# A change to a kernel

A Trainium2 kernel in raw Bass. Each change is traced through the code before it is run; then its result is given, and at the end why.

## The inputs

From the reference program:

~~~python
kernel_name = 'mk_audio_tower_d1_tok_audfeat768_r4_b19ad9'
~~~

The reference program's inputs, by name, type and shape:

~~~text
x: float32 [32, 125, 192]
L0_tok_w: float32 [192, 1]
L0_tok_b: float32 [1]
L0_attn_w_qkv: float32 [576, 192]
L0_attn_b_qkv: float32 [576]
L0_attn_w_proj: float32 [192, 192]
L0_attn_b_proj: float32 [192]
L0_attn_sw_qkv: float32 [576]
L0_attn_sw_proj: float32 [192]
L0_attn_s_a1: float32 [1]
L0_attn_s_attn: float32 [1]
L0_attn_s_a2: float32 [1]
L0_attn_s_a3: float32 [1]
L0_ffn_scale: float32 [192]
L0_ffn_gate_w: float32 [16, 192]
L0_ffn_gate_b: float32 [16]
L0_ffn_w1: float32 [16, 192, 384]
L0_ffn_b1: float32 [16, 384]
L0_ffn_w2: float32 [16, 192, 192]
L0_ffn_b2: float32 [16, 192]
~~~

## The kernel

This version passes the check below. Parts that the changes do not touch are left out, as marked.

~~~python
from contextlib import ExitStack
import numpy as np
import concourse.bass as bass
from concourse import mybir
ALU = mybir.AluOpType
ACT = mybir.ActivationFunctionType
AX = mybir.AxisListType.X
F32 = mybir.dt.float32
F16 = mybir.dt.float16
BF16 = mybir.dt.bfloat16
I8 = mybir.dt.int8
I16 = mybir.dt.int16
I32 = mybir.dt.int32
U16 = mybir.dt.uint16
B, N, C = 32, 125, 192
KEEP = 88
H, DH = 12, 16
E, FF = 16, 192
T = B * KEEP
TT = T // 128
NQ = B // 4
NT = 3 * NQ
MAIN = 96
# ... lines 24 to 33 stand in the diff
RATIO_M = float(np.float32((4.0 / 3.0) * (1.0 - 2.0 ** -9) * (1.0 + 2.0 ** -20))) * 2.0 ** 112
def audio_tower(nc, x, tok_w, tok_b, w_qkv, b_qkv, w_proj, b_proj, sw_qkv, sw_proj, s_a1, s_attn,
                s_a2, s_a3, ffn_scale, gate_w, gate_b, w1, b1, w2, b2, out):
    ctx = ExitStack()
    with ctx:
# ... lines 39 to 42 left out
        def sem(name):
            return ctx.enter_context(nc.semaphore(name))
        out_rows = out.rearrange("b n c -> (b n) c")
        base_dram = nc.dram_tensor("base_rows", (T, C), F32, kind="Internal").ap()
        arena = sb("arena", [128, B * C], F32)
        used = [0]
        def carve(shape, dt, size):
            count = int(np.prod(shape)) * size
            words = (count + 3) // 4
            view = arena[:, used[0]:used[0] + words].bitcast(dt) if dt != F32 else arena[:, used[0]:used[0] + words]
            used[0] += words
            if len(shape) == 2:
                return view.rearrange("p (a b) -> p a b", a=shape[0])
            if len(shape) == 3:
                return view.rearrange("p (a b c) -> p a b c", a=shape[0], b=shape[1])
            return view
# ... lines 59 to 70 left out
        w1s = sb("w1s", [128, 4, E, 2 * FF], F16)
        w2s = sb("w2s", [128, 4, E, C], F16)
        tT = sb("tT", [128, 3, T], F16)
        tE = sb("tE", [128, T], F16)
        fwT = sb("fwT", [MAIN, T], F16)
# ... lines 76 to 100 left out
        idh = sb("idh", [128, 128], F16)
# ... lines 102 to 127 left out
        b2s = sb("b2s", [MAIN, C], F16)
        stage_in = [stage, tT[:, :, :].rearrange("p a b -> p (a b)").bitcast(F32)[:, 0:3072].rearrange("p (e x) -> p e x", e=2)]
        w_nat = tE[0:MAIN, :].bitcast(F32)[:, 0:6 * C].rearrange("p (j c) -> p j c", j=6)
        wp_nat = fwT[:, :].bitcast(F32)[:, 0:2 * C].rearrange("p (j c) -> p j c", j=2)
        w_i8 = fwT[:, :].bitcast(I8)[:, 1536:1536 + 6 * C].rearrange("p (j c) -> p j c", j=6)
        wp_i8 = fwT[:, :].bitcast(I8)[:, 2688:2688 + 2 * C].rearrange("p (j c) -> p j c", j=2)
        w_wide = pTs[0:MAIN, :, :].rearrange("p a b -> p (a b)").bitcast(F16).rearrange("p (j c) -> p j c", j=6)
        wp_wide = S_w[0:MAIN, :, :].rearrange("p a b -> p (a b)").bitcast(BF16)[:, 0:768].rearrange("p (j h d) -> p j h d", j=2, h=H)
        junk = [buf[0:N, :, :].rearrange("p a b -> p (a b)")[:, C * i:C * i + C] for buf in (S_sq, S_e) for i in range(5)]
        diag = [buf[0:N, :, :].rearrange("p a b -> p (a b)").bitcast(F32)[:, 0:4 * N].rearrange("p (b n) -> p b n", b=4)
                for buf in (S_g, S_rho, S_rb, S_ratio)]
# ... lines 139 to 152 stand in the diff
        tw = pTs[:, :, :].rearrange("p a b -> p (a b)")[:, 0:3 * 2 * C].bitcast(F16).rearrange("p (i c) -> p i c", i=3)
        used[0] = 0
        based = [carve([3, C], F32, 4) for _ in range(2)]
        flat = stage[:, :, :].rearrange("p a b -> p (a b)")
        offs = [0]
        def cut(width):
            offs[0] += TT * width
            return flat[:, offs[0] - TT * width:offs[0]].rearrange("p (t w) -> p t w", t=TT)
        gates, marked = cut(E + 8), cut(E + 8)
        best, keep4 = cut(8), cut(8)
        fw, fw2, fwq = cut(E), cut(E), cut(E)
# ... lines 164 to 167 left out
        pS = pb("pS", [128, 4, 512], F32)
        pP = pb("pP", [128, 2, 1024], BF16)
        pO = pb("pO", [128, 512], F32)
        pX = pb("pX", [128, 512], F32)
# ... lines 172 to 174 left out
        xsel_ps = [pS[:, 2 * i:2 * i + 2, :].rearrange("p b (t c) -> p (b t) c", t=2)[:, 0:3, 0:C] for i in range(2)]
        bc_ps = [pO[:, 0:4 * N].rearrange("p (b n) -> p b n", b=4), pX[:, 0:4 * N].rearrange("p (b n) -> p b n", b=4)]
        wT_ps = [pP[:, i, :].bitcast(F16) for i in range(2)]
        wpT_ps = pS[:, 3, :].bitcast(BF16)[:, 0:HC * C].rearrange("p (c n) -> p c n", c=HC)
        xT_ps = pX[:, 0:C].bitcast(F16).rearrange("p (k n) -> p k n", k=3)
        v_ps = pX[0:MAIN, 0:2 * C].rearrange("p (b c) -> p b c", b=2)
        first_ps = [pX] + [pS[:, j, :] for j in range(4)] + [pO]
        v_first = [bank[0:MAIN, 0:2 * C].rearrange("p (b c) -> p b c", b=2) for bank in (pX, pS[:, 0, :])]
# ... lines 183 to 191 stand in the diff
            norm1 high1 low1 pool_steps xT_tail xr_filled xr_drained qk_cast v_8 v_cast
            scores_ready u_ready max_ready w_ready g_ready rho_ready pow_ready sq_ready e_ready
            sum_ready sum1_ready ln_ready y_ready ratio_ready rb_ready p_ready pT_ready pTs_ready o_ready
            o8_ready oq_ready proj_ready pr_a pr_b resid stats2
            dve_chain root2 var2 ssq2 base_ready base_saved norm2 scaled2 high2 low2 tT_filled tT_drained te_copied coeffs
# ... lines 197 to 209 stand in the diff
            return kf[:, col:col + 1]
        def low_halves(eng, pairs, full, done):
            eng.tensor_tensor(pairs[:, :, C:256], full[:, :, CA:C], pairs[:, :, CA:C], ALU.subtract).then_inc(done, 1)
            eng.tensor_tensor(pairs[:, :, 256:384], full[:, :, 0:CA], pairs[:, :, 0:CA], ALU.subtract).then_inc(done, 1)
        def tile_slots(eng, slot):
            for st in range(3):
                slot(st, st, st // 3)
            with eng.Fori(0, 2) as i:
                for st in range(3, 9):
# ... lines 219 to 232 stand in the diff
            def small(dst, src):
                sp.dma_start(dst, src, allow_slow_non_contiguous=True).then_inc(s["small_loaded"], 16)
            sp.dma_start(wtok[:, :], tok_w.rearrange("c o -> o c").partition_broadcast(N) if False else
                         tok_w.rearrange("c o -> (o c)").partition_broadcast(N)).then_inc(s["tok_loaded"], 16)
            for g in range(4):
                sp.dma_start(x_in[:, 8 * g:8 * g + 8, :],
# ... lines 239 to 241 left out
            sp.dma_start(w_nat, w_qkv.rearrange("(j p) c -> p j c", p=MAIN)).then_inc(s["nat_loaded"], 16)
            sp.dma_start(wp_nat, w_proj.rearrange("(j p) c -> p j c", p=MAIN)).then_inc(s["nat_loaded"], 16)
# ... lines 244 to 250 left out
            sp.wait_ge(s["pads_zeroed"], 2)
# ... lines 252 to 255 left out
            sp.wait_ge(s["extra_zero"], 1)
            gT = gate_w.rearrange("e c -> c e")
            for dst, src in ((extra[:, 0:E], gT[0:CA]), (extra[0:CB, E:2 * E], gT[CA:C]),
# ... lines 259 to 263 left out
                sp.dma_start(dst, src, allow_slow_non_contiguous=True).then_inc(s["extra_loaded"], 16)
            def load_pair(r, e):
                st, two = stage_in[r], bass.ds(e, 2)
                loads = [(st[:, :, 0:384], w1[two, 0:CA, :]), (st[:, :, 768:960], w2[two, 0:CA, :])]
                for p in (0, 64):
                    loads += [(st[p:p + CB, :, 384:768], w1[two, CA:C, :]), (st[p:p + CB, :, 960:1152], w2[two, CA:C, :])]
                for dst, src in loads:
                    sp.dma_start(dst, src.rearrange("e k f -> k e f")).then_inc(stage_loaded[r], 16)
                for p in (64, 96):
                    sp.dma_start(st[p:p + 1, :, 1152:1536], b1[two, :].unsqueeze(0)).then_inc(stage_loaded[r], 16)
            sp.wait_ge(s["zeroed"], 7)
            for r in range(2):
# ... lines 276 to 282 stand in the diff
                sp.wait_ge(s["base_ready"], 3 * (q + 1))
                row = 4 * KEEP * q
                sp.dma_start(base_dram[row:row + 3 * KEEP].rearrange("(i p) c -> p i c", p=KEEP),
                             based[r][0:KEEP, :, :]).then_inc(base_saved[r], 16)
                row += 3 * KEEP
                sp.dma_start(base_dram[row:row + 64].rearrange("(i p) c -> p i c", p=TAIL),
                             based[r][MAIN:128, 0:2, :]).then_inc(base_saved[r], 16)
                sp.dma_start(base_dram[row + 64:row + KEEP],
# ... lines 291 to 312 stand in the diff
            pool.memset(qkB[:, :], 0.0).then_inc(s["pads_zeroed"], 1)
            pool.memset(extra[:, :], 0.0).then_inc(s["extra_zero"], 1)
            for t in (idf, idh, idb):
# ... lines 316 to 326 left out
            for t in (WA, WD, stage[:, :, 1152:1536], stage_in[1][:, :, 1152:1536], vq[0], vq[1], wp_wide):
                pool.memset(t[tuple([slice(None)] * len(t.shape))], 0.0).then_inc(s["zeroed"], 1)
            def low_extra():
                pool.wait_ge(s["extra_high"], 4)
                for done, (dst, a, b) in enumerate(((gws[:, 1, :], extra[:, 0:E], gws[:, 0, :]),
                                                    (gws[0:CB, 3, :], extra[0:CB, E:2 * E], gws[0:CB, 2, :]),
                                                    (gws[96:128, 3, :], extra[96:128, 2 * E:3 * E], gws[96:128, 3, :]),
# ... lines 334 to 349 stand in the diff
                for j in range(4):
                    b = 4 * g + j
                    pool.wait_ge(s["ranked"], b + 1)
# ... lines 353 to 373 left out
            def settled():
                pool.sem_inc(s["pool_steps"], 1)
# ... lines 376 to 391 left out
            def slot(st, n, q):
                i, rn = st % 3, (st // 3 + 1) % 2
                if 2 <= st <= NT + 1:
                    pool.wait_ge(s["o8_ready"], n - 1)
                    if st >= 3:
                        pool.wait_ge(s["proj_ready"], n - 2)
                    settled()
                    pool.tensor_copy(oq[:, :], o8[:, :]).then_inc(s["oq_ready"], 1)
                if st == 22:
                    pool.wait_ge(s["nat8"], 8)
                    pool.wait_ge(s["oq_ready"], n - 1)
                    pool.memset(tE[64:128, :], 0.0).then_inc(s["te_ones"], 1)
                    for m, p in enumerate((64, 96)):
                        pool.wait_ge(s["te_ones"], m + 1)
# ... lines 406 to 413 stand in the diff
                    if i == 2:
                        cast_v(q + 1, rn, 0)
                        cast_v(q + 1, rn, 1)
                if i == 2 and st // 3 + 2 < NQ:
                    low_x(q + 2)
            tile_slots(pool, slot)
            for q in range(NQ):
                pool.wait_ge(s["scaled2"], q + 1)
                pool.wait_ge(s["high2"], q + 1)
                low_halves(pool, tw, ts_, s["low2"])
            pool.wait_ge(s["te_ones"], 3)
# ... lines 425 to 430 stand in the diff
            act.wait_ge(s["nat8"], 8)
            act.activation(w_wide[:, :, 0:C], w_i8, ACT.Copy).then_inc(s["nat_wide"], 1)
            act.activation(w_wide[:, :, C:256], w_i8[:, :, CA:C], ACT.Copy).then_inc(s["nat_wide"], 1)
            for j in range(2):
                act.activation(wp_wide[:, j, :, 0:DH], wp_i8[:, j, :].rearrange("p (h d) -> p h d", d=DH),
                               ACT.Copy).then_inc(s["nat_wide"], 1)
            act.wait_ge(s["wt_ps"], 3)
            for dst, src in ((WA, wT_ps[0]), (WD, wT_ps[1])):
                act.activation(dst[:, 0:768].rearrange("p (g d) -> p g d", d=32)[:, :, 0:DH],
                               src[:, 0:2 * C].rearrange("p (g d) -> p g d", d=DH), ACT.Copy).then_inc(s["wt_done"], 1)
                act.activation(dst[:, 768:768 + C], src[:, 2 * C:3 * C], ACT.Copy).then_inc(s["wt_done"], 1)
            act.activation(WpT[:, :, :], wpT_ps, ACT.Copy).then_inc(s["wt_done"], 1)
            def high_extra():
                act.wait_ge(s["extra_scaled"], 1)
                for dst, src in ((gws[:, 0, :], extra[:, 0:E]), (gws[:, 2, :], extra[:, E:2 * E]),
                                 (gws[64:128, 3, :], extra[64:128, 2 * E:3 * E]), (b2s[:, :], extra[0:MAIN, 3 * E:])):
# ... lines 447 to 462 stand in the diff
                if q == 0:
                    high_extra()
                if q == 1:
                    st = stage_in[0]
                    act.wait_ge(s["consts"], 1)
                    act.wait_ge(stage_loaded[0], 128)
                    act.activation(st[64:128, :, 1152:1344], st[64:128, :, 1152:1344], ACT.Copy, scale=WS)
                    act.activation(st[64:128, :, 1344:1536], st[64:128, :, 1344:1536], ACT.Identity, scale=WS,
                                   bias=one_ws[64:128, :]).then_inc(s["bias_scaled"], 1)
                    act.activation(st[:, :, 0:1152], st[:, :, 0:1152], ACT.Copy, scale=WS).then_inc(s["stage_scaled"], 1)
# ... lines 473 to 477 left out
            def high_x(q):
                act.wait_ge(s["norm1"], 3 * q + 3)
                act.activation(xw[:, :, 0:C], xn[:, :, :], ACT.Copy).then_inc(s["high1"], 1)
# ... lines 481 to 486 left out
            def quant_scores(n):
                act.wait_ge(s["scores_ready"], n + 1)
                act.activation(u_all, s_all, ACT.Identity, scale=k(K_UQ)).then_inc(s["u_ready"], 1)
# ... lines 490 to 495 left out
            def slot(st, n, q):
# ... lines 497 to 506 left out
                if 2 <= st <= NT + 1:
# ... lines 508 to 510 left out
                    act.activation(o8[:, :], pO[:, 0:384], ACT.Identity, scale=k(K_CO)).then_inc(s["o8_ready"], 1)
# ... lines 512 to 542 left out
                if st < NT:
                    act.wait_ge(s["ln_ready"], n + 1)
                    act.activation(S_sq[:, :, :], S_sq[:, :, :], ACT.Exp, scale=-1.0).then_inc(s["y_ready"], 1)
# ... lines 546 to 550 left out
            def base_rows(q):
                r = q % 2
                act.wait_ge(s["coeffs"], 1)
                if q >= 2:
                    act.wait_ge(base_saved[r], 48 * (q // 2))
# ... lines 556 to 559 left out
            def last_rows(q):
                act.wait_ge(s["tT_drained"], 6 * q + 6)
                act.activation(tE[0:CB, 4 * KEEP * q:4 * KEEP * (q + 1)], tT[0:CB, 2, 4 * KEEP * q:4 * KEEP * (q + 1)],
                               ACT.Copy).then_inc(s["te_copied"], 1)
            for q in range(NQ):
# ... lines 565 to 567 left out
                act.activation(tw[:, :, 0:C], ts_[:, :, :], ACT.Copy).then_inc(s["high2"], 1)
# ... lines 569 to 578 left out
            for col in (0, 64):
                act.activation(fwide[:, :, col:col + E], fw2[:, :, :], ACT.Copy).then_inc(s["fw_high"], 1)
            for g in range(3):
                act.wait_ge(s["fwT_filled"], g + 1)
# ... lines 583 to 606 stand in the diff
            def link(ins):
                chain[0] += 1
                ins.then_inc(s["dve_chain"], 1)
                dve.wait_ge(s["dve_chain"], chain[0])
# ... lines 611 to 620 left out
            dve.tensor_scalar(scoreb[:, :], score[:, :], sc[0:N, 0:1], None, ALU.add).then_inc(s["score_ready"], 1)
# ... lines 622 to 731 left out
            def slot(st, n, q):
# ... lines 733 to 780 left out
                if st < NT:
                    dve.wait_ge(s["g_ready"], n + 1)
                    dve.wait_ge(s["sq_ready"], n)
                    dve.scalar_tensor_tensor(S_rho[:, :, :], S_g[:, :, :], k(K_X), S_w[:, :, :], ALU.mult,
                                             ALU.subtract).then_inc(s["rho_ready"], 1)
                    dve.wait_ge(s["e_ready"], n)
                    dve.tensor_scalar(S_pow[:, :, :], S_g[:, :, :], 127.0, 128.0, ALU.add, ALU.mult).then_inc(s["pow_ready"], 1)
# ... lines 788 to 792 left out
                if st >= 3:
                    dve.wait_ge(s["pr_b"], n - 2)
                    dve.scalar_tensor_tensor(xsel[:, m, :], pr8[:, :], sc[:, 4:5], xsel[:, m, :], ALU.mult,
                                             ALU.add).then_inc(s["resid"], 1)
# ... lines 797 to 803 left out
                if st < NT:
# ... lines 805 to 812 left out
                    dve.tensor_reduce(esum[:, :], S_e[:, :, :], AX, ALU.add).then_inc(s["sum_ready"], 1)
# ... lines 814 to 818 left out
            for n in range(NT):
                ins = dve.bn_aggr(mv2[:, n, :], stb[:, n, :])
            link(ins)
            mean, var = mv2[:, :, 0], mv2[:, :, 1]
            dve.tensor_scalar(rs[:, 0, :], var, LN_EPS, None, ALU.add).then_inc(s["var2"], 1)
# ... lines 824 to 827 left out
            dve.tensor_scalar(rs[:, 3, :], rs[:, 3, :], LN_EPS, None, ALU.add).then_inc(s["ssq2"], 1)
            dve.wait_ge(s["root2"], 2)
            link(dve.reciprocal(rs[:, 5, :], rs[:, 4, :]))
# ... lines 831 to 837 stand in the diff
                    dve.wait_ge(s["tT_filled"], n + 1)
                    at = 4 * KEEP * q + KEEP * i
                    dve.tensor_copy(tT[:, :, at:at + KEEP], tT_ps[n % 2][:, :, 0:KEEP]).then_inc(s["tT_drained"], 1)
                    at = 4 * KEEP * q + 3 * KEEP + TAIL * i
                    m = min(TAIL, KEEP - TAIL * i)
                    dve.tensor_copy(tT[:, :, at:at + m], tT_ps[n % 2][:, :, MAIN:MAIN + m]).then_inc(s["tT_drained"], 1)
            for q in range(NQ):
# ... lines 845 to 855 left out
                                  ALU.mult).then_inc(s["scaled2"], 1)
                if q:
                    evac_tT(q - 1)
# ... lines 859 to 865 stand in the diff
            dve.tensor_scalar(gates[:, :, 0:E], gate_psum, 1.0 / (XS * WS), None, ALU.mult).then_inc(s["gates_ready"], 1)
            dve.wait_ge(s["gates_ready"], 1)
            for t in range(TT):
                ins = dve.max(best[:, t, :], gates[:, t, 0:E])
            ins.then_inc(s["best_ready"], 1)
# ... lines 871 to 874 left out
            for t in range(TT):
                ins = dve.match_replace(out=marked[:, t, :], in_to_replace=keep4[:, t, :], in_values=gates[:, t, :],
                                        imm_value=POS)
            ins.then_inc(s["marked_ready"], 1)
            dve.tensor_tensor(fw[:, :, :], gates[:, :, 0:E], best[:, :, 0:1].broadcast_to([128, TT, E]),
                              ALU.subtract).then_inc(s["gsub"], 1)
            dve.wait_ge(s["marked_ready"], 1)
            link(dve.tensor_scalar(fwq[:, :, :], marked[:, :, 0:E], POS, None, ALU.is_equal))
            dve.wait_ge(s["gexp"], 1)
            link(dve.tensor_tensor(fw[:, :, :], fw2[:, :, :], fwq[:, :, :], ALU.mult))
            link(dve.tensor_reduce(fsum[:, :], fw[:, :, :], AX, ALU.add))
# ... lines 886 to 935 stand in the diff
            def gather(g):
                pe.wait_ge(s["picked"], 4 * g + 4)
                if g >= 2:
                    pe.wait_ge(s["evac_x"], g - 1)
                for i in range(3):
                    pe.matmul(xsel_ps[g % 2][0:MAIN, i, :], pick[g % 2][:, i, :], x_in[:, 4 * g + i, :],
                              start=True, stop=True)
                    ins = pe.matmul(xsel_ps[g % 2][MAIN:128, i, :], pick[g % 2][:, 3, TAIL * i:TAIL * i + TAIL],
                                    x_in[:, 4 * g + 3, :], start=True, stop=True)
                ins.then_inc(s["gathered"], 1)
            for g in range(NQ):
# ... lines 947 to 952 left out
                if g == 1:
                    pe.wait_ge(s["nat_wide"], 4)
                    for kind in range(2):
                        for j in range(6):
                            ins = pe.transpose(wT_ps[kind][:, MAIN * j:MAIN * j + MAIN],
                                               w_wide[:, j, 128 * kind:128 * kind + 128], idh[0:MAIN, 0:MAIN])
                        ins.then_inc(s["wt_ps"], 1)
                    for c in range(HC):
                        for j in range(2):
                            ins = pe.transpose(wpT_ps[:, c, MAIN * j:MAIN * j + MAIN],
                                               wp_wide[:, j, 4 * c:4 * c + 4, :].rearrange("p h d -> p (h d)"), idb[0:MAIN, 0:MAIN])
                    ins.then_inc(s["wt_ps"], 1)
# ... lines 965 to 970 left out
            pe.wait_ge(s["evac_x"], NQ)
            pe.wait_ge(s["ranked"], B)
            def transpose_x(q, i):
                pe.wait_ge(s["xr_drained"], 11 * q + i)
                src = xw[:, i, :]
                pe.transpose(xT_ps[:, 0, :], src[:, 0:CA], idh[:, :])
                pe.transpose(xT_ps[:, 1, :], src[:, 256:384], idh[:, :])
                pe.transpose(xT_ps[:, 2, :], src[:, CA:CA + 128], idh[:, :]).then_inc(s["xr_filled"], 1)
            def project_qk(q, c, bank=pX):
                pe.wait_ge(s["xr_drained"], 11 * q + (3 + c) if bank is pX else 3)
                pe.wait_ge(s["xT_tail"], 3 * q + 3)
                for kind, W in enumerate((WA, WA, WD)):
                    ins = pe.matmul(bank[:, 0:384], W[:, 128 * c:128 * c + 128], xT[:, kind, :],
                                    start=kind == 0, stop=kind == 2)
                ins.then_inc(s["xr_filled"], 1)
            def project_v(q, h, bank=v_ps):
                pe.wait_ge(s["xr_drained"], 11 * q + (9 + h) if bank is v_ps else 9)
                for b in range(2):
                    i = 2 * h + b
                    for kind, W in enumerate((WA, WA, WD)):
                        ins = pe.matmul(bank[:, b, :], xT[:, kind, MAIN * i:MAIN * i + MAIN], W[:, 768:768 + C], start=kind == 0, stop=kind == 2)
                ins.then_inc(s["xr_filled"], 1)
            def scores(n, Q, i, r):
                pe.wait_ge(s["qk_cast"], 6 * Q + 6)
                pe.wait_ge(s["u_ready"], n)
                for c in range(HC):
                    for rows, at, m, b in ((slice(0, MAIN), MAIN * i, MAIN, i),
                                           (slice(MAIN, 128), 3 * MAIN + TAIL * i, TAIL, 3)):
                        for j in range(4):
                            blk = slice(32 * j, 32 * j + 32)
                            ins = pe.matmul(pS[rows, j, KEEP * c:KEEP * c + KEEP], qT[r][blk, c, at:at + m],
# ... lines 1002 to 1013 left out
            def slot(st, n, q):
# ... lines 1015 to 1029 left out
                if 1 <= st <= NT:
# ... lines 1031 to 1033 left out
                    for h in range(8):
                        ins = pe.transpose(pP[0:KEEP, 0, 128 * h:128 * h + 128], S_p[:, h, :].bitcast(BF16), idb[:, :])
# ... lines 1036 to 1038 left out
                    for h in range(8, 12):
                        ins = pe.transpose(pP[0:KEEP, 1, 128 * (h - 8):128 * (h - 8) + 128], S_p[:, h, :].bitcast(BF16),
# ... lines 1041 to 1048 left out
                if 2 <= st <= NT + 1:
# ... lines 1050 to 1053 left out
                    for c in range(HC):
                        ins = pe.matmul(proj_ps, oq[:, 128 * c:128 * c + 128], WpT[:, c, :],
                                        start=c == 0, stop=c == HC - 1)
                    ins.then_inc(s["proj_ready"], 1)
                if 1 <= st <= NT:
# ... lines 1059 to 1064 left out
                    for c in range(HC):
                        for j in range(4):
                            for b, lo, hi in ((ip, 0, MAIN), (3, MAIN, 128)):
                                ins = pe.matmul(pO[32 * j:32 * j + 32, 128 * c + lo:128 * c + hi],
                                                vq[rp][0:KEEP, b, 4 * c + j, :], pTs[0:KEEP, 3 * j + c, lo:hi],
                                                start=True, stop=True)
                    ins.then_inc(s["o_ready"], 1)
# ... lines 1072 to 1075 left out
            pe.wait_ge(s["xr_drained"], 11 * NQ)
            for q in range(NQ):
                pe.wait_ge(s["low2"], 2 * q + 2)
                for i in range(3):
# ... lines 1080 to 1082 left out
                    src, dst = tw[:, i, :], tT_ps[n % 2]
                    pe.transpose(dst[:, 0, :], src[:, 0:CA], idh[:, :])
                    pe.transpose(dst[:, 1, :], src[:, 256:384], idh[:, :])
                    pe.transpose(dst[:, 2, :], src[:, CA:CA + 128], idh[:, :]).then_inc(s["tT_filled"], 1)
            pe.wait_ge(s["te_copied"], NQ)
# ... lines 1088 to 1090 left out
            for t in range(TT):
                cols = slice(128 * t, 128 * t + 128)
                for n, (lhs, kind) in enumerate(((tT[:, 0, cols], 0), (tT[:, 0, cols], 1), (tT[:, 1, cols], 0),
                                                 (tT[:, 2, cols], 2), (tE[:, cols], 3))):
                    ins = pe.matmul(gate_psum[:, t, :], lhs, gws[:, kind, :], start=n == 0, stop=n == 4)
            ins.then_inc(s["gate_filled"], 1)
            def transpose_weights():
                pe.wait_ge(s["fw_low"], 1)
                for t in range(TT):
                    if t == 16:
                        pe.wait_ge(s["fwT_ready"], 1)
                    ins = pe.transpose(fwT_psum[t // 8][:, 128 * (t % 8):128 * (t % 8) + 128], fwide[:, t, :], idh[:, :])
# ... lines 1103 to 1155 stand in the diff
_OUTS = [((B, KEEP, C), 'float32')]
def kernel(**inputs):
    import numpy as _np
# ... lines 1159 to 1174 left out
~~~

## The check

Each version is built for the chip and then run in the instruction-level simulator with its race detector on. The run must end, and the outputs must be finite and agree with the reference within bounds. A version can fail by a data race, a semaphore race, a deadlock, NaN or inf, wrong values, a read of memory that it has not written, or a refusal by the build. The simulator fills memory that was never written with NaN and refuses most reads of bytes that still belong to an earlier tile.

## Change 1, to the kernel above

~~~diff
--- before.py
+++ after.py
@@ -24,10 +24,13 @@
 TAIL = 32
 HC = 3
 CA, CB = 128, C - 128
+BLOCK = 256
+NB = T // BLOCK
 XS = 16.0
 WS = 64.0
 LN_EPS = 1e-5
 C0 = 0.35815147
+G7 = 7.0 / (1.0 + float(np.exp(-1.702 * 7.0)))
 TINY = 2.0 ** -60
 NEG = -3.0e38
 POS = 3.0e38
@@ -139,14 +142,15 @@
         pick = [buf[0:N, :, :].rearrange("p a b -> p (a b)").bitcast(F32)[:, 0:4 * MAIN].rearrange("p (b n) -> p b n", b=4)
                 for buf in (S_pow, S_p)]
         used[0] = 0
-        glu = carve([2, FF], F32, 4)
-        lin = [carve([2, FF], F32, 4) for _ in range(2)]
-        gsig = [carve([2, FF], F32, 4) for _ in range(2)]
-        act_f = carve([2, FF], F32, 4)
-        aw = [carve([2, 2 * FF], F16, 2) for _ in range(2)]
-        aT = [carve([2, 384], F16, 2) for _ in range(2)]
-        base_in = [carve([C], F32, 4) for _ in range(2)]
-        res = [carve([C], F32, 4) for _ in range(2)]
+        lin = [carve([2, BLOCK], F32, 4) for _ in range(2)]
+        gsig = [carve([2, BLOCK], F32, 4) for _ in range(2)]
+        act_f = [carve([2, BLOCK], F32, 4) for _ in range(2)]
+        av = [carve([3, BLOCK], F16, 2) for _ in range(2)]
+        high_b = [carve([BLOCK], F16, 2) for _ in range(2)]
+        base_in = carve([2, C], F32, 4)
+        base2 = carve([2, C], F32, 4)
+        acc = carve([2, C], F32, 4)
+        res = carve([2, C], F32, 4)
         assert used[0] <= B * C
         tn = S_sq[:, :, :].rearrange("p a b -> p (a b)")[:, 0:3 * C].rearrange("p (i c) -> p i c", i=3)
         ts_ = S_e[:, :, :].rearrange("p a b -> p (a b)")[:, 0:3 * C].rearrange("p (i c) -> p i c", i=3)
@@ -183,9 +187,11 @@
         tT_ps = [b[:, 0:C].bitcast(F16).rearrange("p (k n) -> p k n", k=3) for b in (pX, pO)]
         gate_psum = pP[:, 0, :].bitcast(F32)[:, 0:TT * E].rearrange("p (t e) -> p t e", t=TT)
         fwT_psum = [b[0:MAIN, :].bitcast(F16) for b in (pX, pO, pX)]
-        hid_ps = [pS[:, 0:2, 0:2 * FF], pS[:, 2:4, 0:2 * FF]]
-        aT_ps = [b[:, 0:384].bitcast(F16).rearrange("p (e n) -> p e n", e=2) for b in (pX, pO)]
-        sum_ps = [pP[:, i, :].bitcast(F32)[:, 0:C] for i in range(2)]
+        hidG = [pS[:, i, 0:BLOCK] for i in range(2)]
+        hidL = [pS[:, 2 + i, 0:BLOCK] for i in range(2)]
+        hidC = [pP[:, i, :].bitcast(F32)[:, 0:BLOCK] for i in range(2)]
+        bias_ps = [pP[:, i, :].bitcast(F32)[:, BLOCK:BLOCK + C] for i in range(2)]
+        y_ps = [bank[:, 0:2 * C].rearrange("p (j c) -> p j c", j=2) for bank in (pX, pO)]
         names = """tok_loaded small_loaded pads_zeroed nat_loaded nat8 nat_wide zeroed wt_ps wt_done consts
             iota_ready masks_ready
             scored score_ready diag_ready bcast tied ranked picked gathered evac_x stat_a stat_b var1 root1 rstd1
@@ -197,13 +203,11 @@
             te_ones stage_scaled bias_scaled stage_high stage_low extra_loaded extra_scaled extra_high extra_low extra_zero
             gate_filled gates_ready best_ready keep_ready marked_ready gsub gexp fw_ready fw_zero fw_high fw_low
             fwT_filled fwT_ready
-            h_ready g_done l_done gs_ready a_ready hi_ready lo_ready aT_filled aTs_ready mm2_done
-            res_ready""".split()
+            h_ready l_done gs_ready a_ready hi_ready lo_ready mm2_done bias_used y_used base_loaded
+            out_stored""".split()
         s = {n: sem(n) for n in names}
         x_loaded = [sem(f"x_loaded{i}") for i in range(4)]
         stage_loaded = [sem(f"stage_loaded{i}") for i in range(2)]
-        base_loaded = [sem(f"base_loaded{i}") for i in range(2)]
-        out_stored = [sem(f"out_stored{i}") for i in range(2)]
         base_saved = [sem(f"base_saved{i}") for i in range(2)]
         K_UQ, K_X, K_IX, K_GB, K_C, K_NB2, K_KK, K_CO, K_TINY, K_LNE = range(10)
         def k(col):
@@ -219,14 +223,15 @@
                     slot(st, i * 6 + st, i * 2 + st // 3)
             for st in range(15, NT + 3):
                 slot(st, st, st // 3)
-        def pair_slots(eng, slot):
-            for st in range(16):
+        COLUMNS = ((0, FF, 0), (FF + CA, 2 * FF, FF), (FF, FF + CA, 2 * CA))
+        def block_slots(eng, slot):
+            for st in range(E):
                 slot(st, st, 0)
-            with eng.Fori(1, TT // 2) as i:
-                for st in range(16):
-                    slot(st + 16, i * 16 + st, i)
-            for st in range(16, 19):
-                slot(st + 16 * (TT // 2 - 1), 8 * TT + st - 16, TT // 2)
+            with eng.Fori(1, NB) as i:
+                for st in range(E):
+                    slot(st + E, i * E + st, i)
+            for st in range(E, E + 3):
+                slot(st + E * (NB - 1), E * NB + st - E, NB)
         block = ctx.enter_context(nc.Block())
         @block.sync
         def _(sp):
@@ -276,7 +281,7 @@
                 load_pair(r, 2 * r)
             with sp.Fori(1, E // 4) as i:
                 for r in range(2):
-                    sp.wait_ge(s["stage_low"], i * 20 + 10 * (r - 1))
+                    sp.wait_ge(s["stage_low"], i * 22 + 11 * (r - 1))
                     load_pair(r, i * 4 + 2 * r)
             for q in range(NQ):
                 r = q % 2
@@ -291,22 +296,20 @@
                              based[r][MAIN:MAIN + KEEP - 64, 2, :]).then_inc(base_saved[r], 16)
             for r in range(2):
                 sp.wait_ge(base_saved[r], 48 * NQ // 2)
-            def load_base(r, t):
-                sp.dma_start(base_in[r], base_dram[bass.ts(t, 128), :]).then_inc(base_loaded[r], 16)
-            def store(r, t, count):
-                sp.wait_ge(s["res_ready"], count)
-                sp.dma_start(out_rows[bass.ts(t, 128), :], res[r]).then_inc(out_stored[r], 16)
-            for r in range(2):
-                sp.sem_inc(out_stored[r], 16)
-                load_base(r, r)
-            with sp.Fori(0, TT // 2 - 1) as i:
-                for r in range(2):
-                    store(r, i * 2 + r, i * 2 + (r + 1))
-                    load_base(r, i * 2 + (r + 2))
-            for r in range(2):
-                store(r, TT - 2 + r, TT - 1 + r)
-            for r in range(2):
-                sp.wait_ge(out_stored[r], 16 * TT // 2 + 16)
+            def load_base(b):
+                sp.dma_start(base_in, base_dram[bass.ts(b, BLOCK), :].rearrange("(j p) c -> p j c", p=128)).then_inc(s["base_loaded"], 16)
+            def store(b):
+                sp.dma_start(out_rows[bass.ts(b, BLOCK), :].rearrange("(j p) c -> p j c", p=128), res).then_inc(s["out_stored"], 16)
+            sp.sem_inc(s["out_stored"], 16)
+            load_base(0)
+            with sp.Fori(1, NB) as i:
+                sp.wait_ge(s["bias_used"], i * 2)
+                load_base(i)
+                sp.wait_ge(s["y_used"], i * 2 * E)
+                store(i - 1)
+            sp.wait_ge(s["y_used"], 2 * E * NB)
+            store(NB - 1)
+            sp.wait_ge(s["out_stored"], 16 * NB + 16)
         @block.gpsimd
         def _(pool):
             pool.memset(qkA[:, :], 0.0).then_inc(s["pads_zeroed"], 1)
@@ -334,16 +337,18 @@
                                                     (b2s[64:MAIN, :], extra[64:MAIN, 3 * E:], b2s[64:MAIN, :]))):
                     pool.wait_ge(s["extra_low"], done)
                     pool.tensor_tensor(dst, a, b, ALU.subtract).then_inc(s["extra_low"], 1)
-            def low_expert(m, e, r, half):
-                st, done = stage_in[r][:, half, :], m * 10 + 5 * half
-                pool.wait_ge(s["stage_high"], m * 3 + 3)
-                for k_, (rows, kind, ws, at, width) in enumerate(((slice(0, 128), 0, w1s, 0, 384), (slice(0, CB), 2, w1s, 384, 384),
-                                                                  (slice(96, 128), 3, w1s, 1152, 384), (slice(0, 128), 0, w2s, 768, C),
-                                                                  (slice(0, CB), 2, w2s, 960, C))):
-                    if k_ or half or not isinstance(m, int) or m:
-                        pool.wait_ge(s["stage_low"], done + k_)
-                    pool.tensor_tensor(ws[rows, min(kind + 1, 3), e, :], st[rows, at:at + width],
-                                       ws[rows, kind, e, :], ALU.subtract).then_inc(s["stage_low"], 1)
+            def low_pair(m, e, r, first):
+                st, two = stage_in[r], bass.ds(e, 2)
+                pool.wait_ge(s["stage_high"], m * 7 + 7)
+                parts = [(slice(0, 128), 0, w1s, a, b - a, to) for a, b, to in COLUMNS]
+                parts += [(slice(0, CB), 2, w1s, 384 + a, b - a, to) for a, b, to in COLUMNS]
+                parts += [(slice(96, 128), 3, w1s, 1152 + a, b - a, to) for a, b, to in COLUMNS]
+                parts += [(slice(0, 128), 0, w2s, 768, C, 0), (slice(0, CB), 2, w2s, 960, C, 0)]
+                for done, (rows, kind, ws, at, width, to) in enumerate(parts):
+                    if done or not first:
+                        pool.wait_ge(s["stage_low"], m * 11 + done)
+                    pool.tensor_tensor(ws[rows, min(kind + 1, 3), two, to:to + width], st[rows, :, at:at + width],
+                                       ws[rows, kind, two, to:to + width], ALU.subtract).then_inc(s["stage_low"], 1)
             def pick_tokens(g):
                 if g >= 2:
                     pool.wait_ge(s["gathered"], g - 1)
@@ -406,8 +411,7 @@
                         pool.memset(tE[p:p + 1, :], XS).then_inc(s["te_ones"], 1)
                     pool.wait_ge(s["te_ones"], 3)
                 if i == 0 and st < NT:
-                    for half in range(2):
-                        low_expert(q, q * 2 + half, st // 3 % 2, half)
+                    low_pair(q, q * 2, st // 3 % 2, st == 0)
                 if st // 3 + 1 < NQ:
                     if i == 1:
                         cast_qk(q + 1, rn)
@@ -425,6 +429,18 @@
             pool.wait_ge(s["fw_high"], 2)
             pool.tensor_tensor(fwide[:, :, 32:32 + E], fw2[:, :, :], fwide[:, :, 0:E],
                                ALU.subtract).then_inc(s["fw_low"], 1)
+            def low_values(st, p, it):
+                r = st % 2
+                if st < E * NB:
+                    pool.wait_ge(s["hi_ready"], p * 3 + 1)
+                    if st >= 1:
+                        pool.wait_ge(s["lo_ready"], p * 2)
+                    pool.tensor_tensor(av[r][:, 1, :], act_f[r][:, 0, :], av[r][:, 0, :], ALU.subtract).then_inc(s["lo_ready"], 1)
+                    pool.wait_ge(s["hi_ready"], p * 3 + 3)
+                    pool.wait_ge(s["lo_ready"], p * 2 + 1)
+                    pool.tensor_tensor(av[r][64:128, 2, :], act_f[r][64:128, 1, :], high_b[r][64:128, :],
+                                       ALU.subtract).then_inc(s["lo_ready"], 1)
+            block_slots(pool, low_values)
         @block.scalar
         def _(act):
             act.wait_ge(s["zeroed"], 7)
@@ -447,16 +463,18 @@
                     act.activation(dst, src, ACT.Copy).then_inc(s["extra_high"], 1)
             def high_bias(m, e, r):
                 act.wait_ge(s["bias_scaled"], m + 1)
-                act.activation(w1s[64:128, 3, bass.ds(e, 2), :], stage_in[r][64:128, :, 1152:1536],
-                               ACT.Copy).then_inc(s["stage_high"], 1)
+                for a, b, to in COLUMNS:
+                    act.activation(w1s[64:128, 3, bass.ds(e, 2), to:to + b - a], stage_in[r][64:128, :, 1152 + a:1152 + b],
+                                   ACT.Copy).then_inc(s["stage_high"], 1)
                 act.wait_ge(s["stage_scaled"], m + 1)
                 act.activation(w2s[:, 0:4:2, bass.ds(e, 2), :].rearrange("p k e f -> p e k f"),
                                stage_in[r][:, :, 768:1152].rearrange("p e (k f) -> p e k f", k=2),
                                ACT.Copy).then_inc(s["stage_high"], 1)
             def high_w1(e, r):
-                act.activation(w1s[:, 0:4:2, bass.ds(e, 2), :].rearrange("p k e f -> p e k f"),
-                               stage_in[r][:, :, 0:768].rearrange("p e (k f) -> p e k f", k=2),
-                               ACT.Copy).then_inc(s["stage_high"], 1)
+                for a, b, to in COLUMNS:
+                    act.activation(w1s[:, 0:4:2, bass.ds(e, 2), to:to + b - a].rearrange("p k e f -> p e k f"),
+                                   stage_in[r][:, :, 0:768].rearrange("p e (k f) -> p e k f", k=2)[:, :, :, a:b],
+                                   ACT.Copy).then_inc(s["stage_high"], 1)
             for q in range(NQ):
                 act.wait_ge(s["gathered"], q + 1)
                 act.activation(xsel[:, 3 * q:3 * q + 3, :], xsel_ps[q % 2], ACT.Copy).then_inc(s["evac_x"], 1)
@@ -583,24 +601,27 @@
                 m = min(8, TT - 8 * g)
                 act.activation(fwT[:, 1024 * g:1024 * g + 128 * m], fwT_psum[g][:, 0:128 * m],
                                ACT.Copy).then_inc(s["fwT_ready"], 1)
-            def pair(st, p, it):
+            def gate_values(st, p, it):
                 r = st % 2
-                if 1 <= st <= 8 * TT:
-                    act.wait_ge(s["a_ready"], 2 * p)
-                    if st >= 3:
-                        act.wait_ge(s["aT_filled"], p - 2)
-                    act.activation(aw[1 - r][:, :, 0:FF], act_f, ACT.Copy).then_inc(s["hi_ready"], 1)
-                if st < 8 * TT:
-                    act.wait_ge(s["g_done"], p + 1)
+                if st < E * NB:
+                    act.wait_ge(s["h_ready"], p + 1)
                     if st >= 2:
-                        act.wait_ge(s["a_ready"], 2 * p - 2)
-                    act.activation(gsig[r], glu, ACT.Gelu_apprx_sigmoid).then_inc(s["gs_ready"], 1)
-                if 2 <= st <= 8 * TT + 1:
-                    act.wait_ge(s["aT_filled"], p - 1)
-                    if st >= 4:
-                        act.wait_ge(s["mm2_done"], p - 3)
-                    act.activation(aT[r], aT_ps[r], ACT.Copy).then_inc(s["aTs_ready"], 1)
-            pair_slots(act, pair)
+                        act.wait_ge(s["a_ready"], p * 2 - 2)
+                    act.activation(gsig[r][:, 0, :], hidG[r], ACT.Gelu_apprx_sigmoid,
+                                   scale=1.0 / (XS * WS)).then_inc(s["gs_ready"], 1)
+                    act.activation(gsig[r][64:128, 1, :], hidC[r][0:64, :], ACT.Gelu_apprx_sigmoid,
+                                   scale=1.0 / (XS * WS)).then_inc(s["gs_ready"], 1)
+                    if st >= 2:
+                        act.wait_ge(s["mm2_done"], p - 1)
+                        act.wait_ge(s["lo_ready"], p * 2 - 2)
+                    act.wait_ge(s["a_ready"], p * 2 + 1)
+                    act.activation(av[r][:, 0, :], act_f[r][:, 0, :], ACT.Copy).then_inc(s["hi_ready"], 1)
+                    act.wait_ge(s["a_ready"], p * 2 + 2)
+                    act.activation(high_b[r][64:128, :], act_f[r][64:128, 1, :], ACT.Copy).then_inc(s["hi_ready"], 1)
+                    act.activation(av[r][0:64, 2, :], act_f[r][64:128, 1, :], ACT.Copy).then_inc(s["hi_ready"], 1)
+            for r in range(2):
+                act.wait_ge(base_saved[r], 48 * NQ // 2)
+            block_slots(act, gate_values)
         @block.vector
         def _(dve):
             chain = [0]
@@ -831,7 +852,7 @@
             link(dve.scalar_tensor_tensor(rs[:, 5, :], rs[:, 5, :], XS, rs[:, 2, :], ALU.mult, ALU.mult))
             link(dve.scalar_tensor_tensor(rs[:, 0, :], mean, -1.0, rs[:, 2, :], ALU.mult, ALU.mult))
             dve.tensor_scalar(rs[:, 1, :], rs[:, 2, :], 1.0, None, ALU.add).then_inc(s["coeffs"], 1)
-            dve.wait_ge(s["stage_low"], 5 * E)
+            dve.wait_ge(s["stage_low"], 11 * E // 2)
             def evac_tT(q):
                 for i in range(3):
                     n = 3 * q + i
@@ -859,7 +880,7 @@
             evac_tT(NQ - 1)
             dve.wait_ge(s["scaled2"], NQ)
             dve.wait_ge(s["norm2"], NT)
-            dve.wait_ge(s["stage_low"], 5 * E)
+            dve.wait_ge(s["stage_low"], 11 * E // 2)
             dve.memset(fwide[:, :, :], 0.0).then_inc(s["fw_zero"], 1)
             link(dve.memset(gates[:, :, E:], NEG))
             dve.wait_ge(s["gate_filled"], 1)
@@ -886,50 +907,45 @@
             link(dve.reciprocal(frec[:, :], fsum[:, :]))
             link(dve.tensor_tensor(fwq[:, :, :], fw[:, :, :], frec[:, :].unsqueeze(2).broadcast_to([128, TT, E]), ALU.mult))
             dve.tensor_scalar(fw2[:, :, :], fwq[:, :, :], 256.0, None, ALU.mult).then_inc(s["fw_ready"], 1)
-            link(dve.tensor_scalar(fwq[:, :, :], fwq[:, :, :], 0.25, None, ALU.mult))
-            def finish_tile(tpar, t, iters):
-                dve.wait_ge(s["mm2_done"], t * 8 + 8)
-                dve.wait_ge(base_loaded[tpar], iters * 16 + 16)
-                dve.wait_ge(out_stored[tpar], iters * 16 + 16)
-                dve.scalar_tensor_tensor(res[tpar], sum_ps[tpar], 2.0 ** -14, base_in[tpar], ALU.mult,
-                                         ALU.add).then_inc(s["res_ready"], 1)
-            def pair(st, p, it):
-                r = st % 2
-                if 1 <= st <= 8 * TT:
-                    t = it * 2 + (st % 16) // 8 - (st % 8 == 0)
-                    dve.wait_ge(s["gs_ready"], p)
-                    dve.wait_ge(s["l_done"], p)
+            link(dve.tensor_scalar(fwq[:, :, :], fwq[:, :, :], 1.0 / (XS * WS * WS), None, ALU.mult))
+            def expert_values(st, p, it):
+                r, k_ = st % 2, st % E
+                if st >= 3:
+                    e, b = (st - 3) % E, it if k_ >= 3 else it - 1
+                    dve.wait_ge(s["mm2_done"], p - 2)
+                    if e == 0:
+                        dve.wait_ge(s["bias_used"], b * 2 + 2)
+                    if e == E - 1:
+                        dve.wait_ge(s["out_stored"], b * 16 + 16)
+                    if st >= 4:
+                        dve.wait_ge(s["y_used"], p * 2 - 6)
+                    for j in range(2):
+                        dve.scalar_tensor_tensor((res if e == E - 1 else acc)[:, j, :], y_ps[1 - r][:, j, :],
+                                                 fwq[:, b * 2 + j, e:e + 1], (base2 if e == 0 else acc)[:, j, :],
+                                                 ALU.mult, ALU.add).then_inc(s["y_used"], 1)
+                if st < E * NB:
+                    dve.wait_ge(s["h_ready"], p + 1)
                     if st >= 2:
-                        dve.wait_ge(s["hi_ready"], p - 1)
-                        dve.wait_ge(s["lo_ready"], 2 * p - 2)
-                    for e in range(2):
-                        ee = 2 * ((st - 1) % 8) + e
-                        dve.scalar_tensor_tensor(act_f[:, e, :], gsig[1 - r][:, e, :], fwq[:, t, ee:ee + 1],
-                                                 lin[1 - r][:, e, :], ALU.mult, ALU.mult).then_inc(s["a_ready"], 1)
-                if st < 8 * TT:
-                    dve.wait_ge(s["h_ready"], p + 1)
-                    dve.wait_ge(s["gs_ready"], p)
-                    dve.tensor_scalar(glu, hid_ps[r][:, :, 0:FF], 1.0 / (XS * WS), 7.0, ALU.mult,
-                                      ALU.min).then_inc(s["g_done"], 1)
-                if 1 <= st <= 8 * TT:
-                    dve.wait_ge(s["a_ready"], 2 * p)
-                    dve.wait_ge(s["hi_ready"], p)
-                    low_halves(dve, aw[1 - r], act_f, s["lo_ready"])
-                if st < 8 * TT:
+                        dve.wait_ge(s["a_ready"], p * 2 - 2)
+                    dve.tensor_scalar(lin[r][:, 0, :], hidL[r], -6.0 * XS * WS, 8.0 * XS * WS, ALU.max,
+                                      ALU.min).then_inc(s["l_done"], 1)
+                    dve.tensor_scalar(lin[r][64:128, 1, :], hidC[r][64:128, :], -6.0 * XS * WS, 8.0 * XS * WS, ALU.max,
+                                      ALU.min).then_inc(s["l_done"], 1)
                     if st >= 2:
-                        dve.wait_ge(s["a_ready"], 2 * p - 2)
-                    dve.tensor_scalar(lin[r], hid_ps[r][:, :, FF:2 * FF], -6.0 * XS * WS, 8.0 * XS * WS, ALU.max,
-                                      ALU.min).then_inc(s["l_done"], 1)
-                if st == 12:
-                    finish_tile(0, 0, 0)
-                elif st % 16 == 4 and 16 < st < 8 * TT:
-                    finish_tile(1, it * 2 - 1, it - 1)
-                elif st % 16 == 12 and st < 8 * TT:
-                    finish_tile(0, it * 2, it)
+                        dve.wait_ge(s["hi_ready"], p * 3 - 3)
+                        dve.wait_ge(s["lo_ready"], p * 2 - 2)
+                    for m, rows in enumerate((slice(0, 128), slice(64, 128))):
+                        dve.wait_ge(s["gs_ready"], p * 2 + (m + 1))
+                        dve.wait_ge(s["l_done"], p * 2 + (m + 1))
+                        dve.scalar_tensor_tensor(act_f[r][rows, m, :], gsig[r][rows, m, :], G7, lin[r][rows, m, :], ALU.min,
+                                                 ALU.mult).then_inc(s["a_ready"], 1)
+                    if k_ in (1, 2):
+                        dve.wait_ge(s["base_loaded"], it * 16 + 16)
+                        dve.scalar_tensor_tensor(base2[:, k_ - 1, :], bias_ps[r], 1.0 / (256.0 * WS), base_in[:, k_ - 1, :],
+                                                 ALU.mult, ALU.add).then_inc(s["bias_used"], 1)
             for r in range(2):
                 dve.wait_ge(base_saved[r], 48 * NQ // 2)
-            pair_slots(dve, pair)
-            finish_tile(1, TT - 1, TT // 2 - 1)
+            block_slots(dve, expert_values)
         @block.tensor
         def _(pe):
             pe.wait_ge(s["masks_ready"], 5)
@@ -1103,53 +1119,41 @@
                     if t % 8 == 7 or t == TT - 1:
                         ins.then_inc(s["fwT_filled"], 1)
                 pe.wait_ge(s["fwT_ready"], 3)
-            pe.wait_ge(s["stage_low"], 5 * E)
-            def pair(st, p, it):
-                r = st % 2
-                if st < 8 * TT:
-                    t = it * 2 + (st % 16) // 8
+            pe.wait_ge(s["stage_low"], 11 * E // 2)
+            def products(st, p, it):
+                r, k_ = st % 2, st % E
+                if st == 1:
+                    transpose_weights()
+                if st < E * NB:
                     if st >= 2:
-                        pe.wait_ge(s["l_done"], p - 1)
-                        pe.wait_ge(s["g_done"], p - 1)
-                    for e in range(2):
-                        ee = 2 * (st % 8) + e
-                        for n, (lhs, kind) in enumerate(((tT[:, 0, bass.ts(t, 128)], 0), (tT[:, 0, bass.ts(t, 128)], 1),
-                                                         (tT[:, 1, bass.ts(t, 128)], 0), (tT[:, 2, bass.ts(t, 128)], 2),
-                                                         (tE[:, bass.ts(t, 128)], 3))):
-                            ins = pe.matmul(hid_ps[r][:, e, :], lhs, w1s[:, kind, ee, :], start=n == 0, stop=n == 4)
+                        pe.wait_ge(s["l_done"], p * 2 - 2)
+                        pe.wait_ge(s["gs_ready"], p * 2 - 2)
+                    if k_ in (3, 4):
+                        pe.wait_ge(s["bias_used"], it * 2 + (k_ - 2))
+                    if k_ in (1, 2):
+                        pe.matmul(bias_ps[r], fwT[:, bass.ts(it * 2 + (k_ - 1), 128)], b2s[:, :], start=True, stop=True)
+                    cols = bass.ts(it, BLOCK)
+                    for window, dst in enumerate((hidG[r], hidC[r], hidL[r])):
+                        for n, (kind, rhs) in enumerate(((0, tT[:, 0, cols]), (0, tT[:, 1, cols]), (1, tT[:, 0, cols]),
+                                                         (2, tT[:, 2, cols]), (3, tE[:, cols]))):
+                            ins = pe.matmul(dst, w1s[:, kind, k_, 128 * window:128 * window + 128], rhs, start=n == 0,
+                                            stop=n == 4)
                     ins.then_inc(s["h_ready"], 1)
-                if st == 2:
-                    transpose_weights()
-                if 2 <= st <= 8 * TT + 1:
-                    pe.wait_ge(s["hi_ready"], p - 1)
-                    pe.wait_ge(s["lo_ready"], 2 * p - 2)
+                if 2 <= st <= E * NB + 1:
+                    e = (st - 2) % E
+                    pe.wait_ge(s["hi_ready"], p * 3 - 3)
+                    pe.wait_ge(s["lo_ready"], p * 2 - 2)
                     if st >= 4:
-                        pe.wait_ge(s["aTs_ready"], p - 3)
-                    for e in range(2):
-                        src = aw[r][:, e, :]
-                        dst = aT_ps[r][:, e, :].rearrange("p (k n) -> p k n", k=3)
-                        pe.transpose(dst[:, 0, :], src[:, 0:CA], idh[:, :])
-                        pe.transpose(dst[:, 1, :], src[:, 256:384], idh[:, :])
-                        ins = pe.transpose(dst[:, 2, :], src[:, CA:CA + 128], idh[:, :])
-                    ins.then_inc(s["aT_filled"], 1)
-                if st >= 3:
-                    pst = st - 3
-                    tpar = (pst // 8) % 2
-                    if pst % 8 == 0:
-                        if pst >= 16:
-                            pe.wait_ge(s["res_ready"], it * 2 + (tpar - 1))
-                        pe.matmul(sum_ps[tpar], fwT[:, bass.ts(it * 2 + tpar, 128)], b2s[:, :], start=True, stop=False)
-                    pe.wait_ge(s["aTs_ready"], p - 2)
-                    for e in range(2):
-                        ee = 2 * (pst % 8) + e
-                        src = aT[1 - r][:, e, :].rearrange("p (k n) -> p k n", k=3)
-                        last = pst % 8 == 7 and e == 1
+                        pe.wait_ge(s["y_used"], p * 2 - 6)
+                    for j in range(2):
+                        tok = slice(128 * j, 128 * j + 128)
                         for n, (lhs, kind, rows) in enumerate(((0, 0, 128), (0, 1, 128), (1, 0, 128), (2, 2, 128),
                                                                (2, 3, CB))):
-                            ins = pe.matmul(sum_ps[tpar], src[0:rows, lhs, :], w2s[0:rows, kind, ee, :], start=False,
-                                            stop=last and n == 4)
+                            ins = pe.matmul(y_ps[r][:, j, :], av[r][0:rows, lhs, tok], w2s[0:rows, kind, e, :],
+                                            start=n == 0, stop=n == 4)
                     ins.then_inc(s["mm2_done"], 1)
-            pair_slots(pe, pair)
+            pe.wait_ge(s["gates_ready"], 1)
+            block_slots(pe, products)
 _INS = ['x', 'L0_tok_w', 'L0_tok_b', 'L0_attn_w_qkv', 'L0_attn_b_qkv', 'L0_attn_w_proj', 'L0_attn_b_proj',
         'L0_attn_sw_qkv', 'L0_attn_sw_proj', 'L0_attn_s_a1', 'L0_attn_s_attn', 'L0_attn_s_a2', 'L0_attn_s_a3',
         'L0_ffn_scale', 'L0_ffn_gate_w', 'L0_ffn_gate_b', 'L0_ffn_w1', 'L0_ffn_b1', 'L0_ffn_w2', 'L0_ffn_b2']
~~~

### Trace

1. Hunks in order.
- Constants: `BLOCK`=256, `NB`=2816/256=11, `G7`.
- Arena carve: `lin`, `gsig`, `act_f`, `av`, `high_b`, `base_in`, `base2`, `acc`, `res`.
- PSUM views: `hidG` in pS 0-1, `hidL` in pS 2-3, `hidC` and `bias_ps` in the two pP banks, `y_ps` in pX and pO.
- Semaphore names; `COLUMNS`; `block_slots`.
- SP: `stage_low` counts, `load_base`, `store`.
- Pool: `low_pair`, `low_values`.
- ACT: split `high_bias`/`high_w1`, `gate_values`.
- DVE: new `stage_low` totals, `fwq` scale, `expert_values`.
- PE: `products`.

2. Arena space. In words: `lin` 1024, `gsig` 1024, `act_f` 1024, `av` 768, `high_b` 256, then four of 384 = 1536. The sum is 5632 of 6144. `based` covers words 0-1151, under `lin` and the start of `gsig`. ACT and DVE both wait `base_saved[r]` at 48*8//2 = 192 before `block_slots`, and SP waits the same before `load_base(0)`. Pool writes `av` only after `hi_ready`, which comes from ACT. Earlier arena users in the left-out carves are not visible.

3. Weight columns. `COLUMNS` puts source 0:192 at 0, 320:384 at 192 and 192:320 at 256. Window 0 is gate 0-127. Window 1 is gate 128-191 on rows 0-63 and linear 128-191 on rows 64-127. Window 2 is linear 0-127. DVE multiplies `gsig[:,0]` by `lin[:,0]`, and rows 64:128 of plane 1 by the same rows of `lin`, so features pair correctly. ACT moves `hidC[r][0:64]` to `gsig[r][64:128, 1, :]`. Input and output start on quadrant boundaries, 64 rows each.

4. Staging counts. ACT increments `stage_high` 3+1+3 = 7 per pair; Pool waits `m * 7 + 7`. Pool makes 3+3+3+2 = 11 increments; eight pairs give 88 = `11 * E // 2`. SP at i=1 waits 11 for r=0 (pair 0 done) and 22 for r=1; at i=3 it waits 55 and 66, pairs 4 and 5 done. Bias low works in place on rows 96:128 of kind 3, while rows 0:64 of kind 3 take the low part of kind 2; these are disjoint. The unseen lines that call `high_bias` and `high_w1` are not judged.

5. Slot numbering. Prologue st 0..15 has p=st. The loop has st 16..31, p=16i+k. The tail gives st=176,177,178 with p equal and it=11. Parity of p and st always agrees, since 16 is even.

6. Hidden banks. Slot p overwrites what slot p-2 left. PE waits `l_done` and `gs_ready` at 2p-2, each two per slot, so both readers of p-2 are done. Could `hidC` be rewritten under the `bias_ps` read in the same bank? Bias is produced at k=1 in pP[1] and k=2 in pP[0]. The next writes are at k=3 and k=4, and those wait `bias_used` at 2it+1 and 2it+2. That covers it.

7. Does the `start=True` of `hidC` harm the finished bias beside it? The Trainium skill's PSUM page says such a start clears written-bits over the bank and leaves data readable. Bias is a complete product before then, so nothing is lost. The two `y_ps` halves rest on the same fact, each group finishing before the next opens.

8. ACT and DVE reads of one pP bank. ACT reads `hidC` rows 0:64 while DVE may read rows 64:128. The PSUM page reports different quadrants of one bank run clean. DVE reads `bias_ps` over all 128 rows in the same bank, but only after waiting `gs_ready` at 2p+2, thus after ACT's `hidC` read of that slot.

9. SBUF rotation.
- `gsig[r]`: ACT waits `a_ready` 2p-2.
- `act_f[r]`: DVE waits `hi_ready` 3p-3 and `lo_ready` 2p-2, covering ACT and Pool reads of p-2.
- `av[r]`: ACT waits `mm2_done` p-1, which is index p-2; Pool inherits this through `hi_ready`.
- `high_b`: `lo_ready` 2p-2.
PE waits `hi_ready` 3p-3 and `lo_ready` 2p-2, index p-2 complete in all of `av`. Rows 0:64 of plane 2 come from ACT and 64:128 from Pool, so all 128 rows are written.

10. Output side. PE writes index p-2 into bank r after `y_used` 2p-6 (index p-4 consumed). DVE reads index p-3 from bank 1-r after `mm2_done` p-2. At st=3, e=0, b=0, and it waits `bias_used` 2, incremented at slots 1 and 2. At st=16..18, e=13..15 and b=it-1. `acc` is chained by `y_used` 2p-6, which is slot p-1's pair. At the tail b=10, so `fwq` tiles 20 and 21 of 22 are used.

11. DMA. `load_base(1)` waits `bias_used` 2; DVE's next read waits `base_loaded` 32. `store(0)` waits `y_used` 32, reached at slot 18; DVE writes the next `res` after `out_stored` 32 (16 by `sem_inc`, 16 by the store). Final wait is 16*11+16 = 192, matching. No two transfers of one semaphore overlap.

12. Deadlock? At slot p DVE needs mm2 index p-3, issued in PE slot p-1, which needs `hi_ready` of p-3 and consumption of p-5. ACT needs mm2 index p-2 from PE slot p, which needs consumption of p-4 at DVE slot p-1, itself needing only gates already issued. SP's next base load needs slots 1-2 of the current block only. No cycle forms.

13. Start of the phase. PE waits `gates_ready` before overwriting `gate_psum` in pP[0]. `transpose_weights` runs at st 1 before the first bias product and ends on `fwT_ready` 3, so `fwT` is filled and pX/pO are free before `y_ps` at st 2. ACT finishes its `fwT` copies before its slots, so `transpose_weights` is served.

14. Arithmetic. Gate is unscaled, linear carries 1024, so `act_f` is at most about 7*8*1024 = 57344, which fits fp16. w2 adds 64; `fwq` divides by XS*WS*WS. Bias is divided by 256*64, equal to the old 2^-14. The clamp moves past the gelu, using the gelu's value at 7; the function rises there, and small or negative inputs stay below 7 either way.

15. Weighing. No fault was found. The riskiest new access is `bias_ps` sharing a bank with `hidC`, closed by `pe.wait_ge(s["bias_used"], it * 2 + (k_ - 2))`. The remaining risk is in left-out staging and arena lines. The forecast is a pass.

Verdict before the run: it passes the check (chance of passing: 82 in 100).

### Result

The version passed the check.

## Why change 1 passed

A near version failed with a data race:

~~~text
RaceCondition: Single-core race (core 0)
WRITE(arena) without proper synchronization with prior op READ(arena) that updates base_saved1 to 160, but this WRITE only waited on base_saved1 >= 144. The prior op is SDMA packets on HWDGE queue of SP (qSPDynamicHW) engines 0,1,2,3,4,5,6,7,8,9,10 (#120 on engine 0).
Prior Instruction I-208 :  SP DMACopy wait:S[base_ready]>=24 out=[dt.float32@base_rows_set+473088:[[192, 88], [16896, 3], [1, 192]]] in=[dt.float32@arena_set+576:[[6144, 88], [192, 3], [1, 192]]] queue=qSPDynamicHW mode=Copy oob_is_err=True cce_op=AluOpType.bypass single_packet=False ant_dge_precooked=True  update:S[base_saved1]+=16
[cut]
~~~

From that version to this one:

~~~diff
--- before.py
+++ after.py
@@ -620,4 +620,6 @@
                     act.activation(high_b[r][64:128, :], act_f[r][64:128, 1, :], ACT.Copy).then_inc(s["hi_ready"], 1)
                     act.activation(av[r][0:64, 2, :], act_f[r][64:128, 1, :], ACT.Copy).then_inc(s["hi_ready"], 1)
+            for r in range(2):
+                act.wait_ge(base_saved[r], 48 * NQ // 2)
             block_slots(act, gate_values)
         @block.vector
~~~

The risky reuse is arena memory. `based` holds words 0-1151, so `based[1]` is 576-1151. The second carve puts `lin` at 0-1023 and `gsig` at 1024-2047. ACT's first Gelu, into `gsig[0][:, 0, :]`, writes words 1024-1279 and overlaps the last plane of `based[1]`, which SP's stores to `base_dram` still read.

ACT's `h_ready` wait orders nothing about those stores: the printed PE waits on that path include no `base_saved` wait. The lines that hold are `act.wait_ge(base_saved[r], 48 * NQ // 2)`, 192 for both r, just before `block_slots(act, gate_values)`. The near version differs only by lacking that loop.

Its message fits. The read starts at arena element 576 and waits `base_ready` 24 = 3*(7+1), so it is the first store of q=7, raising `base_saved1` from 144 to 160. The writer had waited only 144, which is ACT's `48 * (q // 2)` in `base_rows` at q=7. DVE has its own 192 wait, so the writer is likely that ACT Gelu; the cut message does not print it.

The deciding rule, from the DMA page, is that data has landed only at the full completion count, here three stores of 16 for each of four q. The simulator pass settles nothing about the chip.

The trace in hindsight. The forecast was right. Step 2 decided it: it found `based` "under `lin` and the start of `gsig`" and cited the 192 wait on both ACT and DVE, exactly the ACT lines the near version lacked. Step 15 nevertheless called the `bias_ps` bank the riskiest place.

Step 12 is false where it says consumption of p-4 at DVE slot p-1 is "itself needing only gates already issued". That consumption waits `mm2_done` p-3, `y_used` 2p-8 once st is at least 4, and at e=0 or e=15 also `bias_used` or `out_stored`. The result leaves its finding of no cycle standing.

Steps 2, 4 and 15 left hidden arena or staging lines open; the passing run found no fault there.

To carry over. When scratch memory is carved again over buffers that stores still read, check that each engine writing the new views is ordered behind the full store count; a wait on one engine does not cover another that no semaphore ties to it.
